# A change to a kernel

A Trainium2 kernel in raw Bass. Each change is traced through the code before it is run; then its result is given, and at the end why.

## The inputs

From the reference program:

~~~python
kernel_name = 'mk_prb_d1_jaxref_r8_c2b5ee'
~~~

The reference program's inputs, by name, type and shape:

~~~text
L0_attn_x: float32 [16, 256, 128]
L0_attn_Wq: float32 [128, 128]
L0_attn_bq: float32 [128]
L0_attn_Wk: float32 [128, 128]
L0_attn_bk: float32 [128]
L0_attn_Wv: float32 [128, 128]
L0_attn_bv: float32 [128]
L0_attn_Wq2: float32 [128, 128]
L0_attn_bq2: float32 [128]
L0_attn_Wk2: float32 [128, 128]
L0_attn_bk2: float32 [128]
L0_attn_Wv2: float32 [128, 128]
L0_attn_bv2: float32 [128]
L0_attn_Wo: float32 [128, 128]
L0_attn_bo: float32 [128]
L0_attn_gamma: float32 [128]
L0_attn_beta: float32 [128]
L0_ffn_wg: float32 [64, 128]
L0_ffn_shared_w1: float32 [768, 128]
L0_ffn_shared_w2: float32 [128, 384]
L0_ffn_expert_w1: float32 [64, 768, 128]
L0_ffn_expert_w2: float32 [64, 128, 384]
~~~

## The kernel

This version passes the check below. Parts that the changes do not touch are left out, as marked.

~~~python
import concourse.bass as bass
from concourse import mybir
from contextlib import ExitStack
def at_least(engine, semaphore, count):
    if count > 0:
        engine.wait_ge(semaphore, count)
def block_kernel(nc, x, weights_d, vectors_d, shared_w, expert_w, const_d, out):
    fp32, fp16, bf16, i32 = mybir.dt.float32, mybir.dt.float16, mybir.dt.bfloat16, mybir.dt.int32
    ALU, ACT, AX = mybir.AluOpType, mybir.ActivationFunctionType, mybir.AxisListType
    P = 128
    B, L, D = x.shape
    T = B * L
    NT = T // P
    TB = L // P
    E = expert_w.shape[0]
    M = 4
    NG = E // M
    CAP, TOPK = 160, 8
    REST = CAP - P
    FC = expert_w.shape[2] // P // 3
    ROW = D + E
    H, DH = 16, D // 16
    EPS_LN, EPS_ATT, EPS_QK = 1e-5, 1e-3, 1e-6
    LOW = -3.0e38
    BEHIND = 22
    RB = 4
    NR = NT // RB
    HALF = NT // 2
    WARM = 18
    ROUTED, LATE = 4, 8
    EARLY = NT - NG - LATE
    assert NG == B and M * NT == P and P + REST == CAP and EARLY == 8
    pieces = [(0, 8), (8, 16), (16, 24), (24, 28), (28, 32)]
    gated = pieces[:3] + [(24, 32)]
    ups = [('s', s) for s in range(EARLY)]
    for g in range(NG):
        ups += [('e', g, 0), ('e', g, 1), ('e', g, 2)]
        ups += [('s', EARLY + g), ('e', g, 3)] if g < NG - 1 else [('e', g, 3), ('s', EARLY + g)]
    ups += [('s', s) for s in range(NT - LATE, NT)]
    up_at = {u: n for n, u in enumerate(ups)}
    downs = [('s', s) for s in range(ROUTED)] + [('fold',), ('fold bias',)] + [('s', s) for s in range(ROUTED, EARLY)]
    for g in range(NG):
        downs += [('e', g - 1, 3)] * (g > 0)
        downs += [('e', g, 0), ('e', g, 1), ('e', g, 2)]
        downs += [('e', g, 3)] * (g == NG - 1) + [('s', EARLY + g)]
    downs += [('s', s) for s in range(NT - LATE, NT)]
    down_at = {u: n for n, u in enumerate(downs)}
    x_uses = [('rows', r) for r in range(NR)] + [('table', 0), ('table', 1), ('first', 0), ('second', 0)]
    a_uses = [('counts', r) for r in range(NR)] + [('table', 0), ('table', 1)]
    q_uses = [('logits', r) for r in range(NR)]
    v_uses = [('first counts',)]
# ... lines 52 to 57 left out
    x_at, a_at, q_at, v_at = ({u: n for n, u in enumerate(uses)} for uses in (x_uses, a_uses, q_uses, v_uses))
# ... lines 59 to 62 left out
    adds_to = {u: max(n, 1) % 2 for n, u in enumerate(scatters)}
    def of_pool(t):
        return t >= 2 * RB and t % RB == RB - 1
    def normalised(end):
        pools = sum(of_pool(t) for t in range(end))
        return end - pools, pools
    BY_PE = (4, 5)
    finals = (0, 1, 2, 3, 6, 7, 4, 5)
    QUAD = 4
    ctx = ExitStack()
    with ctx:
        def sb(name, shape, dt=fp32):
            return ctx.enter_context(nc.sbuf_tensor(name, shape, dt))
        def sem(name):
            return ctx.enter_context(nc.semaphore(name))
        def dram(name, shape, dt=fp32):
            return nc.dram_tensor(name, shape, dt, kind="Internal").ap()
# ... lines 80 to 84 left out
        def const(width):
            nonlocal k
            k += width
            return cpack[:, k - width:k]
        ident, upper_f, before_f = const(P), const(P), const(P)
        earlier, head = const(P), const(P)
# ... lines 91 to 110 left out
        shw = sb("shw", [P, 9 * P])
        x_sb = sb("x_sb", [P, NT, D])
# ... lines 113 to 141 left out
        acs = sb("acs", [P, 2, FC, P])
        with ExitStack() as routing:
            diag = routing.enter_context(nc.sbuf_tensor("diag", [P, NT * (P + 1)], bf16))
            step = routing.enter_context(nc.sbuf_tensor("step", [P, NT, M, NT], bf16))
# ... lines 146 to 158 left out
        bank = [ctx.enter_context(nc.psum_tensor(f"bank{i}", [P, 512], fp32)) for i in range(8)]
        Y, X, A, AQ, AV = bank[3:8]
# ... lines 161 to 172 left out
        acc_in = [[sem(f"acc_in{k}_{h}") for h in range(M)] for k in range(2)]
        out_sem = sem("out_done")
# ... lines 175 to 187 left out
        x_full, x_done, a_full, a_done, q_full, q_done, v_full, v_done, y_full, y_done = (sem(n) for n in
            ("x_full", "x_done", "a_full", "a_done", "q_full", "q_done", "v_full", "v_done", "y_full", "y_done"))
        h2_full, h1_full, si_done, ac_done = sem("h2_full"), sem("h1_full"), sem("silu_done"), sem("act_done")
        xr_done, wr_step, wrest_done = sem("rest_rows_copied"), sem("wrest_step"), sem("wrest_done")
        vrep_ready, dup_step, idxr_ready = sem("vrep_ready"), sem("dup_step"), sem("idx_rest_ready")
        eu_ready, f_ready, qk_ready, qks_step, rq_ready = (sem(n) for n in
            ("eu_ready", "f_ready", "qk_product", "qks_step", "rq_ready"))
        y_stat, y_aggr, var2_ready, rstd2_ready, yg_ready, res_done = (sem(n) for n in
            ("y_stat", "y_aggr", "var2_ready", "rstd2_ready", "yg_ready", "res_done"))
        std2_ready, last_ready = sem("std2_ready"), sem("last_rstd2_ready")
        sum_done, sums_full, fin_done = sem("sum_done"), sem("sums_full"), sem("fin_done")
        block = ctx.enter_context(nc.Block())
        xr = x.rearrange("b (j p) d -> p (b j) d", p=P)
        xng_x = xng[0:T, 0:D].rearrange("(p n) d -> p n d", n=NT)
        xng_g = xng[0:T, D:ROW].rearrange("(p n) d -> p n d", n=NT)
        acc_n = [a[0:T, :].rearrange("(p n) d -> p n d", n=NT) for a in acc]
        out_n = out[0:T, :].rearrange("(n p) d -> p n d", p=P)
        def tiles(r):
            return slice(RB * r, RB * r + RB)
        def wait_normalised(engine, end):
            by_act, by_pool = normalised(end)
            engine.wait_ge(xn_ready, by_act)
            at_least(engine, xp_ready, by_pool)
        def h_view(n, which, width):
            return bank[(2 * n + 2 - which) % 3][:, 0:FC * width].rearrange("p (c n) -> p c n", c=FC)
        N_ACC = -(-((T + P) * D // P) // 1024)
        NA = NT // M
        def acc_back(k, r):
            h = RB * r // NA
            return ew[k][h][:, 0:NA * D].rearrange("p (n d) -> p n d", d=D)[:, RB * r - NA * h:RB * r - NA * h + RB, :]
        @block.sync
        def _(sp):
            def x_block(r):
                first = RB // 2 if r == 0 else 0
                sp.dma_start(x_sb[:, RB * r + first:RB * r + RB, :], xr[:, RB * r + first:RB * r + RB, :]).then_inc(x_in[r], 16)
            def up_weights(g, m):
                sp.dma_start(ew[g % 2][m][:, 0:6 * P], expert_w[M * g + m, :, 0:6 * P]).then_inc(w_in[g % 2][m], 16)
            def down_weights(g, m):
                sp.dma_start(ew[g % 2][m][:, 6 * P:], expert_w[M * g + m, :, 6 * P:]).then_inc(wd_in[g % 2][m], 16)
# ... lines 227 to 244 left out
            def fill(i, k):
                flat = acc[i].rearrange("(p r) d -> p (r d)", p=P)
                n = min(1024, flat.shape[1] - k)
                sp.dma_start(flat[:, k:k + n], (betas, zeros)[i][:, 0:n]).then_inc(acc_set[i], 16)
# ... lines 249 to 254 left out
            def cum_store(r):
                sp.wait_ge(a_done, a_at['counts', r] + 1)
                sp.dma_start(cum_d[:, tiles(r), :], cum[:, r % 4, :, :]).then_inc(cum_out[r], 16)
            def gates_store(h):
                sp.wait_ge(gw_ready, h + 1)
                n = slice(*gated[h])
                sp.dma_start(xng_g[:, n, :], lg[:, n, :]).then_inc(gw_out, 16)
# ... lines 262 to 281 left out
            for k in range(0, 1024 * N_ACC, 1024):
                sp.wait_ge(h1_full, up_at['e', 0, min(k // 1024, 2)] + 1)
                fill(0, k)
                if k == 0:
                    counts_in(3)
            for g in range(NG - 1):
                sp.wait_ge(h1_full, up_at['e', g, 0] + 1)
                up_weights(g + 1, 0)
                if g + 4 < NG:
                    counts_in(g + 4)
                sp.wait_ge(h1_full, up_at['e', g, 1] + 1)
                up_weights(g + 1, 1)
                if g > 0:
                    sp.wait_ge(a_full, a_at['rest', g - 1] + 1)
                down_weights(g + 1, 0)
                sp.wait_ge(h1_full, up_at['e', g, 2] + 1)
                up_weights(g + 1, 2)
                sp.wait_ge(y_full, down_at['e', g, 1] + 1)
                down_weights(g + 1, 1)
                sp.wait_ge(h1_full, up_at['s', EARLY + g] + 1)
                up_weights(g + 1, 3)
                sp.wait_ge(h1_full, up_at['e', g, 3] + 1)
                down_weights(g + 1, 2)
                sp.wait_ge(y_full, down_at['e', g, 2] + 1)
                down_weights(g + 1, 3)
            def acc_landed(k):
                sp.wait_ge(a_full, a_at['rest', NG - 2 + k] + 1)
                for g, m in [u for u in scatters if adds_to[u] == k][-M - 1:]:
                    sp.wait_ge(s_sc[m], 16 * (g + 1))
            def acc_load(k, h):
                n = slice(NA * h, NA * h + NA)
                sp.dma_start(ew[k][h][:, 0:NA * D].rearrange("p (n d) -> p n d", d=D), acc_n[k][:, n, :]).then_inc(acc_in[k][h], 16)
            acc_landed(0)
            acc_load(0, 0)
            acc_load(0, 1)
            acc_landed(1)
            acc_load(0, 2)
            acc_load(0, 3)
            for h in range(M):
                acc_load(1, h)
            for k in range(0, NR, 2):
                sp.wait_ge(fin_done, k + 1)
                sp.dma_start(out_n[:, tiles(finals[k]), :], x_sb[:, tiles(finals[k]), :]).then_inc(out_sem, 16)
            sp.wait_ge(out_sem, 16 * NR)
        @block.gpsimd
        def _(pool):
            pool.memset(half[:, :], -0.5).then_inc(half_set, 1)
            pool.memset(step[:, :, :, :].rearrange("p i m j -> p (i m j)").bitcast(fp32), 1.0 + 127 / 2 ** 16).then_inc(step_set, 1)
            pool.memset(mask[:, 0, :], 0.0).then_inc(step_set, 1)
            def rstd_of(n, k):
                pool.wait_ge(var_ready, 2 * k + 2)
                pool.tensor_tensor(rstd[:, n], var[:, n], half[:, 0:n.stop - n.start], ALU.pow).then_inc(rstd_ready, 1)
                pool.wait_ge(rstd_ready, k + 1)
                pool.tensor_tensor(nb[:, n], negm[:, n], rstd[:, n], ALU.mult).then_inc(nb_ready, 1)
            def row_rstd(r):
                rstd_of(tiles(r), r + 1)
            def normalise(r):
                t = RB * r + RB - 1
                pool.wait_ge(nb_ready, r + 2)
                pool.tensor_scalar(xn[:, t, :], x_sb[:, t, :], rstd[:, t:t + 1], nb[:, t:t + 1], ALU.mult, ALU.add).then_inc(xp_ready, 1)
            def clear(k):
                n = NT * (P + 1) // 3
                pool.memset(diag[:, n * k:n * k + n].bitcast(fp32), 0.0).then_inc(diag_set, 1)
# ... lines 345 to 356 left out
            def tile_bases():
                pool.wait_ge(bounds_done, 1)
                pool.tensor_tensor(jb[:, :, 0:M, 1], base.unsqueeze(2).to_broadcast([P, NG, M]),
                                   block4[:, :].unsqueeze(1).to_broadcast([P, NG, M]), ALU.mult).then_inc(jb_done, 1)
                pool.tensor_copy(jb[:, :, M, 1], base).then_inc(jb_done, 1)
# ... lines 362 to 427 left out
            def scatter(g, m):
# ... lines 429 to 441 left out
                pool.indirect_dma_start(out=acc[adds_to[g, m]],
                                        out_offset=bass.IndirectOffsetOnAxis(ap=idx, axis=0),
                                        in_=src, in_offset=None, compute_op=ALU.add).then_inc(s_sc[m], 16)
            for g in range(2):
                for m in (M, 0, 1, 2, 3):
# ... lines 447 to 464 left out
                    gather(g + 2, 2)
            for m in (3, M):
                scatter(NG - 1, m)
            n = slice(TB * (B - 1), TB * B)
            pool.wait_ge(var2_ready, B)
            pool.tensor_tensor(rstd2[:, n], var2[:, n], half[:, 0:TB], ALU.pow).then_inc(last_ready, 1)
        @block.scalar
        def _(act):
            def load_silu():
                act.activation(scrap[:, 0:1], half[:, 0:1], ACT.Silu)
            def load_exp():
                act.activation(scrap[:, 1:2], half[:, 0:1], ACT.Exp)
            def normalise(r):
                for t in range(RB * r, RB * r + RB - of_pool(RB * r + RB - 1)):
                    act.wait_ge(nb_ready, r + 1 + (t >= RB // 2))
                    act.activation(xn[:, t, :], x_sb[:, t, :], ACT.Identity, scale=rstd[:, t:t + 1], bias=nb[:, t:t + 1]).then_inc(xn_ready, 1)
            def rows_copy(r):
                act.wait_ge(x_full, x_at['rows', r] + 1)
                act.activation(xT[:, r * RB * P:(r + 1) * RB * P], X[:, :], ACT.Copy).then_inc(x_done, 1)
            def logits_copy(r):
                act.wait_ge(q_full, q_at['logits', r] + 1)
                act.activation(lg[:, tiles(r), :].rearrange("p j e -> p (j e)"), AQ[:, 0:RB * E], ACT.Copy).then_inc(q_done, 1)
            def cum_copy(r):
                act.wait_ge(a_full, a_at['counts', r] + 1)
                if r > 3:
                    act.wait_ge(cum_out[r - 4], 16)
                act.activation(cum[:, r % 4, :, :].rearrange("e j t -> e (j t)"), A[0:E, :], ACT.Copy).then_inc(a_done, 1)
            def silu(unit):
                n = up_at[unit]
                width = P if unit[0] == 's' else CAP
                act.wait_ge(h2_full, n + 1)
                act.activation(si[:, n % 2, :, 0:width], h_view(n, 2, width), ACT.Silu).then_inc(si_done, 1)
# ... lines 497 to 502 left out
            def narrow_copy(q):
                act.wait_ge(x_full, x_at['table', q] + 1)
                at_least(act, v_ready, q - 1)
                act.activation(nar[:, :], X[:, 0:P + 2 * (M + 1)], ACT.Copy).then_inc(x_done, 1)
# ... lines 507 to 516 left out
            def second_copy():
                act.wait_ge(x_full, x_at['second', 0] + 1)
                act.activation(xe[:, 0, 1, 0:P], X[:, 2 * P:3 * P], ACT.Copy).then_inc(x_done, 1)
            def pair_copy(g):
                act.wait_ge(x_full, x_at['pair', g] + 1)
                act.activation(xe[:, g % 2, 2:4, 0:P], X[:, 0:2 * P].rearrange("p (m r) -> p m r", m=2), ACT.Copy).then_inc(x_done, 1)
            def y_copy(g, m):
                act.wait_ge(y_full, down_at['e', g, m] + 1)
                at_least(act, s_sc[m], 16 * g)
                act.activation(ys[:, m, :], Y[:, 0:P], ACT.Copy,
                               scale=gath[:, g % 2, m, D + M * g + m:D + M * g + m + 1]).then_inc(y_done, 1)
            def rest_copy(g):
                act.wait_ge(wrest_done, g + 1)
                act.wait_ge(a_full, a_at['rest', g] + 1)
                act.activation(ys[:, M, :], A[:, 0:P], ACT.Copy, scale=wrest[:, g % 2:g % 2 + 1]).then_inc(a_done, 1)
            def sum_copy(g):
                act.wait_ge(a_full, a_at['sum', g] + 1)
                at_least(act, s_sc[M], 16 * g)
                act.activation(ys[:, M + 1, :], A[:, 0:P], ACT.Copy).then_inc(a_done, 1)
# ... lines 536 to 542 left out
            def values_copy(a):
                act.wait_ge(v_full, v_at['values', a] + 1)
                if a > 0:
                    act.wait_ge(q_full, q_at['out', a - 1] + 1)
                act.activation(vT[:, :], AV[:, 0:L], ACT.Identity, bias=bvc[:, 0:1]).then_inc(v_done, 1)
# ... lines 548 to 604 left out
            for g in range(NG):
# ... lines 606 to 625 left out
                if g > 0:
                    sum_copy(g - 1)
                y_copy(g, 1)
                if g == NG - 1:
                    silu(('e', g, 3))
                    y_copy(g, 2)
                silu(('s', EARLY + g))
                if g + 3 < NG:
                    narrow_copy(g + 3)
                if g < NG - 1:
                    silu(('e', g, 3))
                    out_copy(g + 1)
                    y_copy(g, 2)
# ... lines 639 to 642 left out
            y_copy(NG - 1, 3)
            rest_copy(NG - 1)
            sum_copy(NG - 1)
            for s in range(NT - LATE, NT):
                silu(('s', s))
            for k in range(1, NR, 2):
                act.wait_ge(fin_done, k + 1)
                act.dma_start(out_n[:, tiles(finals[k]), :], x_sb[:, tiles(finals[k]), :]).then_inc(out_sem, 16)
        @block.vector
        def _(dve):
            dve.memset(ones[:, :], 1.0).then_inc(ones_set, 1)
            def statistics_of(n):
                for t in range(n.start, n.stop):
                    dve.bn_stats(st[:, t, :], x_sb[:, t, :]).then_inc(stat_d, 1)
                dve.wait_ge(stat_d, n.stop)
                for t in range(n.start, n.stop):
                    dve.bn_aggr(mv[:, t, :], st[:, t, :]).then_inc(aggr_d, 1)
                dve.wait_ge(aggr_d, n.stop)
                dve.tensor_scalar(var[:, n], mv[:, n, 1], EPS_LN, None, ALU.add).then_inc(var_ready, 1)
                dve.tensor_scalar(negm[:, n], mv[:, n, 0], -1.0, None, ALU.mult).then_inc(var_ready, 1)
            def statistics(r):
                dve.wait_ge(x_in[r], 16)
                statistics_of(tiles(r))
            def shared_mul(s):
                n = up_at['s', s]
                dve.wait_ge(si_done, n + 1)
                dve.wait_ge(h1_full, n + 1)
                if s > 1:
                    dve.wait_ge(y_full, down_at['s', s - 2] + 1)
                dve.tensor_tensor(acs[:, s % 2, :, :], si[:, n % 2, :, 0:P], h_view(n, 1, P), ALU.mult).then_inc(ac_done, 1)
            def expert_mul(g, m):
                n = up_at['e', g, m]
                dve.wait_ge(si_done, n + 1)
                dve.wait_ge(h1_full, n + 1)
                if g > 1:
                    dve.wait_ge(a_full, a_at['rest', g - 2] + 1)
                dve.tensor_tensor(ac[:, g % 2, m, :, :], si[:, n % 2, :, :], h_view(n, 1, CAP), ALU.mult).then_inc(ac_done, 1)
            def shared_add(s):
                dve.wait_ge(y_full, down_at['s', s] + 1)
                wait_normalised(dve, s + 1)
                if s >= BEHIND:
                    dve.wait_ge(res_done, s + 1)
                dve.tensor_tensor(x_sb[:, s, :], x_sb[:, s, :], Y[:, 0:P], ALU.add).then_inc(y_done, 1)
            def shared_add4(s):
                dve.wait_ge(y_full, down_at['s', s + RB - 1] + 1)
                wait_normalised(dve, s + RB)
                n = slice(s, s + RB)
                dve.tensor_tensor(x_sb[:, n, :], x_sb[:, n, :], Y[:, :].rearrange("p (j d) -> p j d", d=D), ALU.add).then_inc(y_done, RB)
            def largest(r):
                dve.wait_ge(q_done, q_at['logits', r] + 1)
                for t in range(RB * r, RB * r + RB):
                    dve.max(top[:, t, :], lg[:, t, :]).then_inc(top_ready, 1)
            def chosen(r):
# ... lines 696 to 699 left out
                dve.tensor_scalar(mask[:, RB * r + 1:RB * r + RB + 1, :].rearrange("p n e -> p (n e)"), left[:, :, :].rearrange("p n e -> p (n e)"),
                                  LOW / 3, None, ALU.is_lt, ALU.add, accum_out=unused[:, r:r + 1]).then_inc(mask_ready, 1)
            def diagonal(first, end):
                dve.wait_ge(mask_ready, end // RB)
                dve.wait_ge(diag_set, 3)
                dve.tensor_scalar(diag[:, :].rearrange("p (n k) -> p n k", k=P + 1)[:, first:end, 0:P].rearrange("p n (m j) -> p n m j", m=M)[:, :, :, 0],
                                  mask[:, first + 1:end + 1, 0:M], 1.0, None, ALU.mult, ALU.add, accum_out=unused[:, NR + 1:NR + 2]).then_inc(diag_ready, 1)
            def weights_of(h):
                n = slice(*gated[h])
                dve.wait_ge(etop_ready, h + 1 + (h == 3))
                dve.tensor_reduce(tsum[:, n], topm[:, n, :], AX.X, ALU.add).then_inc(tsum_ready, 1)
                dve.wait_ge(tsum_ready, h + 1)
                dve.reciprocal(wt[:, n], tsum[:, n]).then_inc(wt_ready, 1)
# ... lines 713 to 739 left out
            def narrow(q):
                part = X if q == 0 else nar
                return part[:, 0:P], part[:, P:P + 2 * (M + 1)].rearrange("p (k a) -> p k a", a=2)
# ... lines 743 to 788 left out
            def rest_same(g):
                dve.wait_ge(a_full, a_at['same', g] + 1)
                dve.tensor_scalar(eq[:, g % 2, :], A[:, 0:P], float(T // 2), v_rest[:, g:g + 1], ALU.add, ALU.is_equal).then_inc(a_done, 1)
            def rest_first(g):
                dve.wait_ge(a_done, a_at['same', g] + 1)
                dve.scalar_tensor_tensor(dup_t[:, :], eq[:, g % 2, :], 1.0, earlier[:, :], ALU.mult, ALU.mult, accum_out=dup[:, 0:1]).then_inc(dup_step, 1)
                dve.wait_ge(dup_step, 3 * g + 1)
                dve.tensor_scalar(first_[:, :], dup[:, :], 0.5, None, ALU.is_lt).then_inc(dup_step, 1)
                dve.wait_ge(dup_step, 3 * g + 2)
                dve.scalar_tensor_tensor(vr[:, :], v_rest[:, g:g + 1], cols[:, 5:6], first_[:, :], ALU.subtract, ALU.mult).then_inc(dup_step, 1)
                dve.wait_ge(dup_step, 3 * g + 3)
                if g > 1:
                    dve.wait_ge(s_sc[M], 16 * (g - 1))
                dve.tensor_scalar(idx_r[:, g % 2:g % 2 + 1], vr[:, :], cols[:, 5:6], None, ALU.add).then_inc(idxr_ready, 1)
# ... lines 803 to 818 left out
            def qk_product(a):
                dve.wait_ge(f_ready, a + 1)
                dve.tensor_tensor(qk[:, :, :], f[:, :, 0:D], f[:, :, D:2 * D], ALU.mult).then_inc(qk_ready, 1)
            def qk_sum(a):
                dve.wait_ge(qk_ready, a + 1)
                dve.tensor_reduce(qks[:, :, :], qk[:, :, :].rearrange("p j (h d) -> p j h d", h=H), AX.X, ALU.add).then_inc(qks_step, 1)
# ... lines 825 to 829 left out
            def heads(a):
                dve.wait_ge(v_full, v_at['kq', a] + 1)
                if a > 0:
                    dve.wait_ge(q_full, q_at['out', a - 1] + 1)
                dve.tensor_tensor(S_s[:, :].rearrange("p (i d) -> p i d", i=M), AV[:, 0:32].unsqueeze(1).to_broadcast([P, M, 32]),
                                  head.rearrange("p (i d) -> p i d", i=M), ALU.mult).then_inc(v_done, 1)
            def attention_scale(a):
                dve.wait_ge(q_full, q_at['out', a] + 1)
                dve.wait_ge(rq_ready, a + 1)
                if a > 0:
                    dve.wait_ge(v_full, v_at['out T', a - 1] + 1)
                dve.tensor_tensor(o_s[:, :, :].rearrange("p j (h d) -> p (j h) d", h=H),
                                  AQ[:, 0:TB * D].rearrange("p (n d) -> p n d", d=DH),
                                  rq[:, :, :].rearrange("p j h -> p (j h)").unsqueeze(2).to_broadcast([P, TB * H, DH]),
                                  ALU.mult).then_inc(q_done, 1)
# ... lines 845 to 850 left out
            def attention_y(a):
                n = slice(TB * a, TB * a + TB)
                dve.wait_ge(q_full, q_at['project', a] + 1)
                dve.wait_ge(xb_ready, a + 1)
                dve.tensor_tensor(xn[:, n, :], AQ[:, 0:TB * D].rearrange("p (j n) -> p j n", j=TB), xn[:, n, :], ALU.add).then_inc(q_done, 1)
            def attention_stats(a):
                n = slice(TB * a, TB * a + TB)
                dve.wait_ge(q_done, q_at['project', a] + 1)
                for j in range(TB):
                    dve.bn_stats(st2[:, j, :], xn[:, TB * a + j, :]).then_inc(y_stat, 1)
                dve.wait_ge(y_stat, TB * (a + 1))
                for j in range(TB):
                    dve.bn_aggr(mv2[:, TB * a + j, :], st2[:, j, :]).then_inc(y_aggr, 1)
                dve.wait_ge(y_aggr, TB * (a + 1))
                dve.tensor_scalar(var2[:, n], mv2[:, n, 1], EPS_ATT, None, ALU.add).then_inc(var2_ready, 1)
            def finish(a):
                if a % QUAD == 0:
                    n = slice(TB * a, TB * min(a + QUAD, B - 1))
                    dve.wait_ge(std2_ready, a // QUAD + 1)
                    dve.reciprocal(rstd2[:, n], rstd2[:, n]).then_inc(rstd2_ready, 1)
                if a < B - 1:
                    dve.wait_ge(rstd2_ready, a // QUAD + 1)
                else:
                    dve.wait_ge(last_ready, 1)
                at_least(dve, res_done, TB * a)
                for j in range(TB):
                    t = TB * a + j
                    dve.scalar_tensor_tensor(yg[:, j, :], xn[:, t, :], mv2[:, t, 0:1], gamma_b, ALU.subtract, ALU.mult).then_inc(yg_ready, 1)
                dve.wait_ge(yg_ready, TB * (a + 1))
                if TB * a < BEHIND:
                    dve.wait_ge(y_done, down_at['s', min(TB * a + TB, BEHIND) - 1] + 1)
                for j in range(TB):
                    t = TB * a + j
                    dve.scalar_tensor_tensor(x_sb[:, t, :], yg[:, j, :], rstd2[:, t:t + 1], x_sb[:, t, :], ALU.mult, ALU.add).then_inc(res_done, 1)
# ... lines 885 to 930 left out
            for g in range(NG):
# ... lines 932 to 959 left out
                    qk_inverse(a)
                    if a > 1:
                        offset(a)
                if a < B:
                    heads(a)
                expert_mul(g, 2)
                rest_same(g)
                rest_first(g)
                if g == NG - 1:
                    expert_mul(g, 3)
                shared_mul(EARLY + g)
                if a < B:
                    attention_scale(a)
                if g == NG - 2:
                    finish(g - QUAD + 1)
                if g + 3 < NG:
                    table_compare(g + 3)
                if g < NG - 1:
                    expert_mul(g, 3)
                if g + 3 < NG:
                    table_tokens(g + 3)
                if a < B:
                    attention_y(a)
                if g == NG - 1:
                    finish(NG - 3)
                shared_add(EARLY + g)
                if g == 0:
                    attention_stats(0)
                if a < B:
                    attention_stats(a)
            def add_first(r):
                dve.wait_ge(acc_in[0][RB * r // NA], 16)
                dve.wait_ge(res_done, RB * (r + 1))
                dve.wait_ge(y_done, down_at['s', RB * r + RB - 1] + 1)
                dve.tensor_tensor(x_sb[:, tiles(r), :], x_sb[:, tiles(r), :], acc_back(0, r), ALU.add).then_inc(sum_done, 1)
            def add_second(r):
                dve.wait_ge(acc_in[1][RB * r // NA], 16)
                dve.wait_ge(sum_done, [k for k in finals if k not in BY_PE].index(r) + 1)
                dve.tensor_tensor(x_sb[:, tiles(r), :], x_sb[:, tiles(r), :], acc_back(1, r), ALU.add).then_inc(fin_done, 1)
            def add_sums(k):
                r = BY_PE[k]
                dve.wait_ge(sums_full, k + 1)
                dve.wait_ge(res_done, RB * (r + 1))
                dve.wait_ge(y_done, down_at['s', RB * r + RB - 1] + 1)
                dve.tensor_tensor(x_sb[:, tiles(r), :], x_sb[:, tiles(r), :], (X, A)[k][:, :].rearrange("p (n d) -> p n d", d=D), ALU.add).then_inc(fin_done, 1)
            finish(NG - 2)
            for s in range(24, 27):
                shared_mul(s)
                if s == 26:
                    finish(NG - 1)
                shared_add(s)
            shared_mul(27)
            add_first(0)
            add_first(1)
            shared_add(27)
            shared_mul(28)
            add_first(2)
            add_first(3)
            shared_add(28)
            shared_mul(29)
            add_first(6)
            shared_add(29)
            shared_mul(30)
            add_second(0)
            add_second(1)
            shared_add(30)
            shared_mul(31)
            add_second(2)
            add_second(3)
            shared_add(31)
            add_first(7)
            add_second(6)
            add_second(7)
            add_sums(0)
            add_sums(1)
        @block.tensor
        def _(pe):
            def rows_up(r):
                at_least(pe, x_done, x_at['rows', r])
                for j in range(RB):
                    if r == 0 or j == 0:
                        wait_normalised(pe, j + 1 if r == 0 else RB * (r + 1))
                    last = pe.transpose(X[:, j * P:(j + 1) * P], xn[:, RB * r + j, :], ident)
                last.then_inc(x_full, 1)
            def logits(r):
                pe.wait_ge(x_done, x_at['rows', r] + 1)
                if r == 0:
                    pe.wait_ge(s_wg, 16)
# ... lines 1048 to 1072 left out
            def fold_weights():
                pe.wait_ge(y_done, down_at['fold',])
                pe.matmul(Y[:, 0:D], wqT_s, w2_s[:, 0, :], start=True, stop=True)
                pe.matmul(Y[:, D:2 * D], wkT_s, w2_s[:, 1, :], start=True, stop=True)
                pe.matmul(Y[:, 2 * D:3 * D], wvT_s, w2_s[:, 2, :], start=True, stop=True).then_inc(y_full, 1)
            def fold_bias():
                pe.wait_ge(brep_done, 4)
                pe.wait_ge(y_done, down_at['fold bias',])
                for k in range(2):
                    pe.matmul(Y[:, k * D:(k + 1) * D], brep[:, k, :], w2_s[:, k, :], start=True, stop=True)
                pe.matmul(Y[:, 2 * D:2 * D + 1], w2_s[:, 2, :], bcol[:, 2:3], start=True, stop=True).then_inc(y_full, 1)
            def shared_up(s, halves=(1, 0)):
                n = up_at['s', s]
                pe.wait_ge(x_done, x_at['rows', s // RB] + 1)
                for half_ in halves:
                    if half_ == 1:
                        at_least(pe, ac_done, n - 1)
                    else:
                        at_least(pe, si_done, n)
                    for c in range(FC):
                        k = half_ * FC + c
                        last = pe.matmul(h_view(n, half_ + 1, P)[:, c, :], shw[:, k * P:(k + 1) * P], xT[:, s * P:(s + 1) * P],
                                         start=True, stop=True)
                    last.then_inc(h2_full if half_ else h1_full, 1)
            def shared_down(s):
                early = s < EARLY
                k = s % RB if early else 0
                pe.wait_ge(ac_done, up_at['s', s] + 1)
                at_least(pe, y_done, down_at['s', s - k])
                for c in range(FC):
                    last = pe.matmul(Y[:, k * P:(k + 1) * P], acs[:, s % 2, c, :], shw[:, (2 * FC + c) * P:(2 * FC + c + 1) * P],
                                     start=(c == 0), stop=(c == FC - 1))
                last.then_inc(y_full, 1)
            def table(q):
                pe.wait_ge(a_done, a_at['table', q])
                if q == 0:
                    pe.wait_ge(cum0_done, 1)
                pe.wait_ge(hot_step, 3 * q + 4)
                pe.wait_ge(x_done, x_at['table', q])
                if q > 0:
                    pe.wait_ge(cumB_in[q % 3], 16 * (M + 1) * (q // 3 + (q % 3 > 0)))
                rows_ = ohr[:, :, :].rearrange("p m r -> p (m r)")
                within = cum0[:, :] if q == 0 else cumL[:, q % 3, :]
                pe.matmul(X[:, 0:P], rows_, within, start=True, stop=True)
                if q == 0:
                    pe.wait_ge(jb_done, 4)
                pe.matmul(X[:, P:P + 8], oh[:, 0:P], jb[:, q, 0:M, :].rearrange("p m a -> p (m a)"), start=True, stop=True)
                pe.matmul(X[:, P + 8:P + 10], rows_, jb[:, q, M, :], start=True, stop=True).then_inc(x_full, 1)
                if q == 0:
                    for m in range(M):
                        last = pe.matmul(A[:, m * P:(m + 1) * P], ohm[:, m, :], cum0[:, :], start=True, stop=True)
                else:
                    last = pe.matmul(A[:, :], oh[:, 0:P], cumB[:, q % 3, :, :].rearrange("p m t -> p (m t)"), start=True, stop=True)
                last.then_inc(a_full, 1)
            def first_rows(g):
                p = g % 2
                pe.wait_ge(x_done, x_at['first', g])
                for k, m in enumerate((M, 0, 1) if g > 0 else (M, 0)):
                    pe.wait_ge(g_in[p][m], 16 * (g // 2) + 16)
                    last = pe.transpose(X[:, k * P:(k + 1) * P], gath[:, p, m, 0:D], ident)
                last.then_inc(x_full, 1)
            def second_rows():
                pe.wait_ge(x_done, x_at['second', 0])
                pe.wait_ge(g_in[0][1], 16)
                pe.transpose(X[:, 2 * P:3 * P], gath[:, 0, 1, 0:D], ident).then_inc(x_full, 1)
# ... lines 1138 to 1161 left out
            def down(g, m):
                pe.wait_ge(ac_done, up_at['e', g, m] + 1)
                pe.wait_ge(y_done, down_at['e', g, m])
                pe.wait_ge(wd_in[g % 2][m], 16 * (g // 2) + 16)
                for c in range(FC):
                    last = pe.matmul(Y[:, 0:P], ac[:, g % 2, m, c, 0:P], ew[g % 2][m][:, (6 + c) * P:(7 + c) * P],
                                     start=(c == 0), stop=(c == FC - 1))
                last.then_inc(y_full, 1)
            def down_rest(g):
                pe.wait_ge(a_done, a_at['rest', g])
                for c in range(FC):
                    for m in range(M):
                        last = pe.matmul(A[32 * m:32 * m + 32, 0:P], ac[:, g % 2, m, c, P:CAP], ew[g % 2][m][:, (6 + c) * P:(7 + c) * P],
                                         start=(c == 0), stop=(c == FC - 1))
                last.then_inc(a_full, 1)
            def rest_sum(g):
                pe.wait_ge(a_done, a_at['sum', g])
                pe.matmul(A[:, 0:P], eq[:, g % 2, :], ys[:, M, :], start=True, stop=True).then_inc(a_full, 1)
            def rest_turn(g):
                pe.wait_ge(vrep_ready, g + 1)
                pe.wait_ge(a_done, a_at['same', g])
                if g == 0:
                    pe.wait_ge(brep_done, 2)
                pe.matmul(A[:, 0:P], vrep[:, :], ident16[:, :], start=True, stop=True).then_inc(a_full, 1)
# ... lines 1186 to 1196 left out
            def values(a):
                pe.wait_ge(v_done, v_at['values', a])
                pe.matmul(AV[:, 0:L], wqkv[:, 2 * D:3 * D], xT[:, a * L:(a + 1) * L], start=True, stop=True).then_inc(v_full, 1)
# ... lines 1200 to 1207 left out
            def attention_out(a):
                pe.wait_ge(v_done, v_at['kq', a] + 1)
                pe.wait_ge(q_done, q_at['out', a])
                for j in range(TB):
                    last = pe.matmul(AQ[:, j * D:(j + 1) * D], vT[:, j * P:(j + 1) * P], S_s[:, :], start=True, stop=True)
                last.then_inc(q_full, 1)
# ... lines 1214 to 1219 left out
            def out_projection(a):
                pe.wait_ge(v_done, v_at['out T', a] + 1)
                pe.wait_ge(q_done, q_at['project', a])
                for j in range(TB):
                    last = pe.matmul(AQ[:, j * D:(j + 1) * D], oT_s[:, j * P:(j + 1) * P], wo_s, start=True, stop=True)
                last.then_inc(q_full, 1)
# ... lines 1226 to 1278 left out
            for g in range(NG):
# ... lines 1280 to 1299 left out
                    keys_queries(a)
                down(g, 0)
                up(g, 2)
                if g > 0:
                    rest_sum(g - 1)
                down(g, 1)
                if g < NG - 1:
                    shared_up(EARLY + g, (1,))
                    rest_turn(g)
                    shared_up(EARLY + g, (0,))
                    attention_out(a)
                else:
                    rest_turn(g)
                if g + 3 < NG:
                    table(g + 3)
                up(g, 3)
                if a < B:
                    out_T(a)
                down(g, 2)
                if g + 1 < NG:
                    first_rows(g + 1)
                    out_projection(a)
                    shared_down(EARLY + g)
            shared_up(EARLY + NG - 1)
            down(NG - 1, 3)
            down_rest(NG - 1)
            shared_down(EARLY + NG - 1)
            rest_sum(NG - 1)
            shared_up(NT - LATE)
            for s in range(NT - LATE + 1, NT):
                shared_up(s)
                shared_down(s - 1)
            shared_down(NT - 1)
            pe.wait_ge(x_done, x_at['pair', NG - 1] + 1)
            pe.wait_ge(a_done, a_at['sum', NG - 1] + 1)
            for i in range(2):
                for k, r in enumerate(BY_PE):
                    pe.wait_ge(acc_in[i][RB * r // NA], 16)
                    last = pe.matmul((X, A)[k][:, :], ident, acc_back(i, r).rearrange("p n d -> p (n d)"), start=(i == 0), stop=(i == 1))
                    if i == 1:
                        last.then_inc(sums_full, 1)
def kernel(**inputs):
    import numpy as _np
    import concourse.bacc as _bacc
    from concourse import mybir as _mybir
    from concourse.bass_utils import run_bass_kernel_spmd as _run
    a = {n: _np.asarray(v) for n, v in inputs.items()}
    P, M = 128, 4
    x = a['L0_attn_x']
    B, L, D = x.shape
    NT = B * L // P
    def packed(w1, w2):
        up = _np.swapaxes(w1, -1, -2)
        down = _np.swapaxes(w2, -1, -2)
        c = down.shape[-2] // P
        down = down.reshape(down.shape[:-2] + (c, P, D))
        down = _np.swapaxes(down, -3, -2).reshape(down.shape[:-3] + (P, c * D))
        return _np.concatenate([up, down], axis=-1)
    def layer(n):
        return a['L0_attn_' + n]
    arrays = {'x': x}
    arrays['weights'] = _np.concatenate(
        [layer('Wq').T, layer('Wk').T, layer('Wv').T, layer('Wq2'), layer('Wk2'), layer('Wv2'), layer('Wo'),
         a['L0_ffn_wg'].T] + [layer(n)[:, None] for n in ('bq', 'bk', 'bv', 'bv2')], axis=1)
    arrays['vectors'] = _np.concatenate([layer(n) for n in ('bq2', 'bk2', 'bo', 'gamma', 'beta')])
    arrays['shared_w'] = packed(a['L0_ffn_shared_w1'], a['L0_ffn_shared_w2'])
    arrays['expert_w'] = packed(a['L0_ffn_expert_w1'], a['L0_ffn_expert_w2'])
    p = _np.arange(P)
    row, col = p[:, None], p[None, :]
    rest = P + p % 32
    cols = _np.stack([p, p, p, p, rest, B * L + p, B * L + p + P, -_np.ones(P)], axis=1)
    block4 = (row // 32 == _np.arange(M)[None, :])
    jrow = _np.concatenate([block4 * (row % 32 + 1), row % 32 + 1], axis=1)
    constants = [
        row == col,
        row <= col,
        (row // 32 == col // 32) & (row < col),
        col < row,
        row // 8 == col // 8,
        _np.broadcast_to(_np.arange(160)[None, :], (P, 160)),
        cols, block4, jrow]
    arrays['constants'] = _np.concatenate(constants, axis=1).astype(_np.float32)
    nc = _bacc.Bacc("TRN2", target_bir_lowering=False, num_devices=1)
    given, args = {}, []
    for n, v in arrays.items():
        v = _np.ascontiguousarray(v)
        given[f"in_{n}"] = v
        args.append(nc.dram_tensor(f"in_{n}", v.shape, _mybir.dt.from_np(v.dtype), kind="ExternalInput").ap())
    args.append(nc.dram_tensor("out_0", (B * L + P, D), _mybir.dt.float32, kind="ExternalOutput").ap())
    block_kernel(nc, *args)
    r = _run(nc, [given], core_ids=[0])
    return r.results[0]["out_0"][:B * L].reshape(B, L, D)
~~~

## The check

Each version is built for the chip and then run in the instruction-level simulator with its race detector on. The run must end, and the outputs must be finite and agree with the reference within bounds. A version can fail by a data race, a semaphore race, a deadlock, NaN or inf, wrong values, a read of memory that it has not written, or a refusal by the build. The simulator fills memory that was never written with NaN and refuses most reads of bytes that still belong to an earlier tile. The race detector takes semaphore waits and drains, with what follows from them, as order. Queue order serves between TensorE's matmuls and transposes, except in the row-tile case below; on another engine it does not order a compute instruction's write after an earlier compute instruction's read, whatever the distance. It also counts as data races, when nothing orders them, two engines on one PSUM bank and 32-partition quadrant, reads included; two matmuls from different row tiles of one tiling mode into one bank and quadrant; and two Pool instructions in which different Q7 cores both read or both write the same 16 partitions, the cores being counted from each operand's start partition. A wait on an engine's compute instruction covers its earlier compute instructions. Most reads of SBUF or PSUM bytes last written under another tensor's name are refused, padding included.

## Change 1, to the kernel above

~~~diff
--- before.py
+++ after.py
@@ -22,27 +22,30 @@
     H, DH = 16, D // 16
     EPS_LN, EPS_ATT, EPS_QK = 1e-5, 1e-3, 1e-6
     LOW = -3.0e38
-    BEHIND = 22
+    BEHIND = 21
     RB = 4
     NR = NT // RB
     HALF = NT // 2
     WARM = 18
-    ROUTED, LATE = 4, 8
-    EARLY = NT - NG - LATE
-    assert NG == B and M * NT == P and P + REST == CAP and EARLY == 8
+    ROUTED, EARLY, LATE = 4, 8, 10
+    assert NG == B and M * NT == P and P + REST == CAP
+    unit = {g: EARLY + g for g in range(NG - 3)}
+    unit[NG - 1] = EARLY + NG - 3
+    assert EARLY + len(unit) + LATE == NT
     pieces = [(0, 8), (8, 16), (16, 24), (24, 28), (28, 32)]
     gated = pieces[:3] + [(24, 32)]
     ups = [('s', s) for s in range(EARLY)]
     for g in range(NG):
         ups += [('e', g, 0), ('e', g, 1), ('e', g, 2)]
-        ups += [('s', EARLY + g), ('e', g, 3)] if g < NG - 1 else [('e', g, 3), ('s', EARLY + g)]
+        ups += [('s', unit[g]), ('e', g, 3)] if g in unit and g < NG - 1 else [('e', g, 3)]
+    ups += [('s', unit[NG - 1])]
     ups += [('s', s) for s in range(NT - LATE, NT)]
     up_at = {u: n for n, u in enumerate(ups)}
     downs = [('s', s) for s in range(ROUTED)] + [('fold',), ('fold bias',)] + [('s', s) for s in range(ROUTED, EARLY)]
     for g in range(NG):
         downs += [('e', g - 1, 3)] * (g > 0)
         downs += [('e', g, 0), ('e', g, 1), ('e', g, 2)]
-        downs += [('e', g, 3)] * (g == NG - 1) + [('s', EARLY + g)]
+        downs += [('e', g, 3)] * (g == NG - 1) + [('s', unit.get(g))] * (g in unit)
     downs += [('s', s) for s in range(NT - LATE, NT)]
     down_at = {u: n for n, u in enumerate(downs)}
     x_uses = [('rows', r) for r in range(NR)] + [('table', 0), ('table', 1), ('first', 0), ('second', 0)]
@@ -66,8 +69,6 @@
     def normalised(end):
         pools = sum(of_pool(t) for t in range(end))
         return end - pools, pools
-    BY_PE = (4, 5)
-    finals = (0, 1, 2, 3, 6, 7, 4, 5)
     QUAD = 4
     ctx = ExitStack()
     with ctx:
@@ -195,7 +196,7 @@
         y_stat, y_aggr, var2_ready, rstd2_ready, yg_ready, res_done = (sem(n) for n in
             ("y_stat", "y_aggr", "var2_ready", "rstd2_ready", "yg_ready", "res_done"))
         std2_ready, last_ready = sem("std2_ready"), sem("last_rstd2_ready")
-        sum_done, sums_full, fin_done = sem("sum_done"), sem("sums_full"), sem("fin_done")
+        sum_done, both_done, fin_done = sem("first_added"), sem("accumulators_added"), sem("fin_done")
         block = ctx.enter_context(nc.Block())
         xr = x.rearrange("b (j p) d -> p (b j) d", p=P)
         xng_x = xng[0:T, 0:D].rearrange("(p n) d -> p n d", n=NT)
@@ -298,7 +299,7 @@
                 up_weights(g + 1, 2)
                 sp.wait_ge(y_full, down_at['e', g, 1] + 1)
                 down_weights(g + 1, 1)
-                sp.wait_ge(h1_full, up_at['s', EARLY + g] + 1)
+                sp.wait_ge(h1_full, up_at['s', unit[g]] + 1 if g in unit else up_at['e', g, 2] + 1)
                 up_weights(g + 1, 3)
                 sp.wait_ge(h1_full, up_at['e', g, 3] + 1)
                 down_weights(g + 1, 2)
@@ -312,17 +313,17 @@
                 n = slice(NA * h, NA * h + NA)
                 sp.dma_start(ew[k][h][:, 0:NA * D].rearrange("p (n d) -> p n d", d=D), acc_n[k][:, n, :]).then_inc(acc_in[k][h], 16)
             acc_landed(0)
-            acc_load(0, 0)
-            acc_load(0, 1)
+            for h in range(M):
+                acc_load(0, h)
             acc_landed(1)
-            acc_load(0, 2)
-            acc_load(0, 3)
             for h in range(M):
                 acc_load(1, h)
             for k in range(0, NR, 2):
                 sp.wait_ge(fin_done, k + 1)
-                sp.dma_start(out_n[:, tiles(finals[k]), :], x_sb[:, tiles(finals[k]), :]).then_inc(out_sem, 16)
-            sp.wait_ge(out_sem, 16 * NR)
+                sp.dma_start(out_n[:, tiles(k), :], x_sb[:, tiles(k), :]).then_inc(out_sem, 16)
+            sp.wait_ge(y_done, down_at['s', NT - 1] + 1)
+            sp.dma_start(out_n[:, NT - 1:NT, :], x_sb[:, NT - 1:NT, :]).then_inc(out_sem, 16)
+            sp.wait_ge(out_sem, 16 * (NR + 1))
         @block.gpsimd
         def _(pool):
             pool.memset(half[:, :], -0.5).then_inc(half_set, 1)
@@ -468,6 +469,15 @@
             n = slice(TB * (B - 1), TB * B)
             pool.wait_ge(var2_ready, B)
             pool.tensor_tensor(rstd2[:, n], var2[:, n], half[:, 0:TB], ALU.pow).then_inc(last_ready, 1)
+            for r in range(4):
+                pool.wait_ge(acc_in[0][RB * r // NA], 16)
+                pool.wait_ge(res_done, RB * (r + 1))
+                pool.wait_ge(y_done, down_at['s', RB * r + RB - 1] + 1)
+                pool.tensor_tensor(x_sb[:, tiles(r), :], x_sb[:, tiles(r), :], acc_back(0, r), ALU.add).then_inc(sum_done, 1)
+            for r in range(4, NR):
+                pool.wait_ge(acc_in[0][RB * r // NA], 16)
+                pool.wait_ge(acc_in[1][RB * r // NA], 16)
+                pool.tensor_tensor(acc_back(0, r), acc_back(0, r), acc_back(1, r), ALU.add).then_inc(both_done, 1)
         @block.scalar
         def _(act):
             def load_silu():
@@ -629,7 +639,8 @@
                 if g == NG - 1:
                     silu(('e', g, 3))
                     y_copy(g, 2)
-                silu(('s', EARLY + g))
+                if g in unit:
+                    silu(('s', unit[g]))
                 if g + 3 < NG:
                     narrow_copy(g + 3)
                 if g < NG - 1:
@@ -646,8 +657,9 @@
             for s in range(NT - LATE, NT):
                 silu(('s', s))
             for k in range(1, NR, 2):
+                n = slice(RB * k, min(RB * k + RB, NT - 1))
                 act.wait_ge(fin_done, k + 1)
-                act.dma_start(out_n[:, tiles(finals[k]), :], x_sb[:, tiles(finals[k]), :]).then_inc(out_sem, 16)
+                act.dma_start(out_n[:, n, :], x_sb[:, n, :]).then_inc(out_sem, 16)
         @block.vector
         def _(dve):
             dve.memset(ones[:, :], 1.0).then_inc(ones_set, 1)
@@ -682,7 +694,10 @@
                 wait_normalised(dve, s + 1)
                 if s >= BEHIND:
                     dve.wait_ge(res_done, s + 1)
-                dve.tensor_tensor(x_sb[:, s, :], x_sb[:, s, :], Y[:, 0:P], ALU.add).then_inc(y_done, 1)
+                if s == NT - 1:
+                    dve.wait_ge(fin_done, NR)
+                where = X if s >= NT - LATE and s % 2 == 1 else Y
+                dve.tensor_tensor(x_sb[:, s, :], x_sb[:, s, :], where[:, 0:P], ALU.add).then_inc(y_done, 1)
             def shared_add4(s):
                 dve.wait_ge(y_full, down_at['s', s + RB - 1] + 1)
                 wait_normalised(dve, s + RB)
@@ -963,12 +978,15 @@
                 if a < B:
                     heads(a)
                 expert_mul(g, 2)
+                if a < B and g not in unit:
+                    attention_scale(a)
                 rest_same(g)
                 rest_first(g)
                 if g == NG - 1:
                     expert_mul(g, 3)
-                shared_mul(EARLY + g)
-                if a < B:
+                if g in unit:
+                    shared_mul(unit[g])
+                if a < B and g in unit:
                     attention_scale(a)
                 if g == NG - 2:
                     finish(g - QUAD + 1)
@@ -982,56 +1000,43 @@
                     attention_y(a)
                 if g == NG - 1:
                     finish(NG - 3)
-                shared_add(EARLY + g)
+                if g in unit:
+                    shared_add(unit[g])
                 if g == 0:
                     attention_stats(0)
                 if a < B:
                     attention_stats(a)
-            def add_first(r):
-                dve.wait_ge(acc_in[0][RB * r // NA], 16)
-                dve.wait_ge(res_done, RB * (r + 1))
-                dve.wait_ge(y_done, down_at['s', RB * r + RB - 1] + 1)
-                dve.tensor_tensor(x_sb[:, tiles(r), :], x_sb[:, tiles(r), :], acc_back(0, r), ALU.add).then_inc(sum_done, 1)
             def add_second(r):
                 dve.wait_ge(acc_in[1][RB * r // NA], 16)
-                dve.wait_ge(sum_done, [k for k in finals if k not in BY_PE].index(r) + 1)
+                dve.wait_ge(sum_done, r + 1)
                 dve.tensor_tensor(x_sb[:, tiles(r), :], x_sb[:, tiles(r), :], acc_back(1, r), ALU.add).then_inc(fin_done, 1)
-            def add_sums(k):
-                r = BY_PE[k]
-                dve.wait_ge(sums_full, k + 1)
+            def add_both(r):
+                dve.wait_ge(both_done, r - 3)
                 dve.wait_ge(res_done, RB * (r + 1))
-                dve.wait_ge(y_done, down_at['s', RB * r + RB - 1] + 1)
-                dve.tensor_tensor(x_sb[:, tiles(r), :], x_sb[:, tiles(r), :], (X, A)[k][:, :].rearrange("p (n d) -> p n d", d=D), ALU.add).then_inc(fin_done, 1)
+                dve.wait_ge(y_done, down_at['s', min(RB * r + RB, NT - 1) - 1] + 1)
+                dve.tensor_tensor(x_sb[:, tiles(r), :], x_sb[:, tiles(r), :], acc_back(0, r), ALU.add).then_inc(fin_done, 1)
             finish(NG - 2)
-            for s in range(24, 27):
+            for s in range(NT - LATE, 28):
                 shared_mul(s)
-                if s == 26:
+                if s == 24:
                     finish(NG - 1)
                 shared_add(s)
-            shared_mul(27)
-            add_first(0)
-            add_first(1)
-            shared_add(27)
             shared_mul(28)
-            add_first(2)
-            add_first(3)
+            add_second(0)
+            add_second(1)
             shared_add(28)
             shared_mul(29)
-            add_first(6)
-            shared_add(29)
-            shared_mul(30)
-            add_second(0)
-            add_second(1)
-            shared_add(30)
-            shared_mul(31)
             add_second(2)
             add_second(3)
+            shared_mul(30)
+            add_both(4)
+            shared_add(29)
+            shared_mul(31)
+            add_both(5)
+            shared_add(30)
+            add_both(6)
+            add_both(7)
             shared_add(31)
-            add_first(7)
-            add_second(6)
-            add_second(7)
-            add_sums(0)
-            add_sums(1)
         @block.tensor
         def _(pe):
             def rows_up(r):
@@ -1095,12 +1100,15 @@
                                          start=True, stop=True)
                     last.then_inc(h2_full if half_ else h1_full, 1)
             def shared_down(s):
-                early = s < EARLY
+                early, late = s < EARLY, s >= NT - LATE
                 k = s % RB if early else 0
+                where = X if late and s % 2 == 1 else Y
                 pe.wait_ge(ac_done, up_at['s', s] + 1)
-                at_least(pe, y_done, down_at['s', s - k])
+                if s == NT - LATE + 1:
+                    pe.wait_ge(x_done, x_at['pair', NG - 1] + 1)
+                at_least(pe, y_done, down_at['s', s - k] if early else down_at['s', s] - (s > NT - LATE))
                 for c in range(FC):
-                    last = pe.matmul(Y[:, k * P:(k + 1) * P], acs[:, s % 2, c, :], shw[:, (2 * FC + c) * P:(2 * FC + c + 1) * P],
+                    last = pe.matmul(where[:, k * P:(k + 1) * P], acs[:, s % 2, c, :], shw[:, (2 * FC + c) * P:(2 * FC + c + 1) * P],
                                      start=(c == 0), stop=(c == FC - 1))
                 last.then_inc(y_full, 1)
             def table(q):
@@ -1303,12 +1311,15 @@
                 if g > 0:
                     rest_sum(g - 1)
                 down(g, 1)
-                if g < NG - 1:
-                    shared_up(EARLY + g, (1,))
+                if g == NG - 1:
                     rest_turn(g)
-                    shared_up(EARLY + g, (0,))
+                elif g in unit:
+                    shared_up(unit[g], (1,))
+                    rest_turn(g)
+                    shared_up(unit[g], (0,))
                     attention_out(a)
                 else:
+                    attention_out(a)
                     rest_turn(g)
                 if g + 3 < NG:
                     table(g + 3)
@@ -1319,25 +1330,21 @@
                 if g + 1 < NG:
                     first_rows(g + 1)
                     out_projection(a)
-                    shared_down(EARLY + g)
-            shared_up(EARLY + NG - 1)
+                    if g in unit:
+                        shared_down(unit[g])
+            shared_up(unit[NG - 1])
             down(NG - 1, 3)
             down_rest(NG - 1)
-            shared_down(EARLY + NG - 1)
+            shared_down(unit[NG - 1])
             rest_sum(NG - 1)
             shared_up(NT - LATE)
-            for s in range(NT - LATE + 1, NT):
+            for s in range(NT - LATE + 1, NT - 2):
                 shared_up(s)
                 shared_down(s - 1)
-            shared_down(NT - 1)
-            pe.wait_ge(x_done, x_at['pair', NG - 1] + 1)
-            pe.wait_ge(a_done, a_at['sum', NG - 1] + 1)
-            for i in range(2):
-                for k, r in enumerate(BY_PE):
-                    pe.wait_ge(acc_in[i][RB * r // NA], 16)
-                    last = pe.matmul((X, A)[k][:, :], ident, acc_back(i, r).rearrange("p n d -> p (n d)"), start=(i == 0), stop=(i == 1))
-                    if i == 1:
-                        last.then_inc(sums_full, 1)
+            shared_up(NT - 2)
+            shared_up(NT - 1)
+            for s in range(NT - 3, NT):
+                shared_down(s)
 def kernel(**inputs):
     import numpy as _np
     import concourse.bacc as _bacc
~~~

### Trace

1. Hunks in order.
- Constants: BEHIND 22 to 21, LATE 8 to 10, new dict `unit`; the lists `ups` and `downs` are rebuilt.
- `BY_PE` and `finals` go; `sums_full` is replaced by `both_done`.
- SP: another wait before `up_weights(g + 1, 3)`; all four `acc_load(0, h)` precede `acc_landed(1)`; outputs go in order 0..7, plus one DMA for tile 31.
- Pool: eight new adds, on `x_sb` for r<4 and on `ew[0]` for r>=4.
- ACT: `silu` of a unit is conditional; the last output is cut to tiles 28..30.
- DVE: `shared_add` reads X or Y; `attention_scale` moves for g not in `unit`; the tail is rewritten.
- PE: late odd `shared_down` uses X; `attention_out` goes before `rest_turn` for two groups; the PE sums are gone.

2. Sizes. M*NT==P gives NT=32, and the old EARLY==8 gives NG=B=16, so TB=2. `unit` maps 0..12 to 8..20 and 15 to 21. Late units are 22..31, and 8+14+10=32, so the assertion holds.

3. Do `ups` and `downs` match the queues? For g=5, PE issues up(5,2), shared_up(13), up(5,3), as listed. For g=13 the list has e0,e1,e2,e3, and PE skips the shared unit. For g=15 it is e0..e3 and then s21; PE runs `shared_up(unit[NG - 1])` after the loop. ACT's and DVE's printed orders agree. On the down side, g=13 ends at e(13,2), and e(13,3) opens g=14. After e(15,3) comes s21, as PE issues `down(NG - 1, 3)`, `shared_down(unit[NG - 1])`. Counts and queues agree.

4. H banks with adjacent e2,e3. h2 of n is in bank 2n%3, last used by h1 of n-2; `ac_done >= n-1` covers that multiply. h1 of n shares a bank with h2 of n-1; `si_done >= n` covers it. The arithmetic depends on n only, so dropping units leaves it intact. The `si` slot n%2 is freed by the multiply n-2, which h2_full implies.

5. SP weights. For g=13, `up_at['e', g, 2] + 1` guards ew[0][3], whose up part was last read by up(12,3). That matmul precedes up(13,2) on PE, so the wait covers it. Could acc_load(0,2) or (0,3) hit live weights? `acc_landed(0)` waits for `a_at['rest', 14]`; down_rest(14) reads all four ew[0][m] and is the group's last reader by the same convention that the weight loads rest on. The placement of down(14,3) is left out. The load is 8*128 columns of 9*128, within the tile.

6. attention_scale for g=13, a=14. DVE: heads, expert_mul(13,2), attention_scale(14), rest_same(13). PE: down(13,1), attention_out(14), rest_turn(13), up(13,3). attention_out needs heads and an earlier q_done; attention_scale needs that output and `rq_ready`. Does attention_out or anything before it need rest_same(13)? No printed line does: rest_turn follows attention_out, and `rest_same` then waits for rest_turn. The producer of `rq_ready` is in left-out lines and cannot be judged. A and AQ are different banks, and each bank's own use order is unchanged. No cycle on the printed lines.

7. BEHIND=21. finish(10) handles t=20,21: 20<21, so it waits for y_done of s=min(22,21)-1=20, which DVE adds in g=12. Tile 21 receives the attention first, and `shared_add(21)` waits for res_done>=22. Should finish wait for s=21 it would be stuck for good, since DVE itself adds 21 only in g=15, but `min(TB * a + TB, BEHIND) - 1` is 20. finish(11) has 22>=21 and takes no y wait. The tile-21 write against ACT's normalise read is ordered through PE's wait_normalised before the rows that feed attention.

8. Late Y/X alternation. s=22 uses Y and waits y_done>=down_at[22], everything earlier. s=23 uses X, after x_done of ('pair',15), X's earlier last user. s=24 uses Y with y_done>=down_at[24]-1, so add(22) is done. s=31 uses X with add(29) done. In this stretch only DVE increments y_done, in s order, so the counts name one addition each. DVE reads one bank while PE writes the other; no PSUM collision as the Trainium skill's PSUM page describes.

9. Tail deadlock check. PE: up29, down28, up30, up31, down29, down30, down31. DVE: mul28, add_second 0,1, add28, mul29, add_second 2,3, mul30, add_both4, add29, mul31, add_both5, add30, add_both6,7, add31.
- up30 needs ac through 28; up31 needs mul29. Both are available without later adds.
- mul30 needs y_full of 28, mul31 that of 29; down29 needs add27. Satisfied.
- down31 needs add29, which precedes mul31 on DVE. Satisfied.
- finish(15) before add24 needs last_ready; Pool issues that before its new waits, and scatter(15,M) needs sum_copy(15), which precedes silu(22) on ACT, with rest_sum(15) preceding shared_up(22) on PE.
All the waits can be met.

10. Pool adds. For r=3: tiles 12..15 wait res_done>=16 and y_done of s=15, so DVE has finished both additions there; DVE next touches them at `add_second`, after sum_done r+1 and acc_in[1]. For r=4..7, h is 2 or 3; both acc_in waits precede the in-place write into ew[0][h]. PE's readers of ew[0] are done before the DMA that was waited for. All operands are SBUF, legal for GpSimd, with every core on its own partitions. `add_both(r)` waits both_done r-3: 1..4, matching.

11. Ends. fin_done comes from add_second 0..3 and add_both 4..7, so value k+1 means block k. add_both(7) needs y_done of s=30, just added, and writes tiles 28..31. add31 waits `fin_done, NR`=8 and res_done>=32. ACT's k=7 DMA takes 28..30, so it does not read the tile that add31 writes. SP sends tile 31 after y_done total. Output increments: 4+4+1=9, equal to `16 * (NR + 1)`.

12. Removed parts. The `sums_full` waits leave with add_sums; the A bank has no late user. `finals` has no remaining printed use. SBUF does not grow.

13. Weighing. No fault was found. The riskiest new access is Pool's `x_sb` addition across engines, closed by `pool.wait_ge(res_done, RB * (r + 1))` with the y_done wait, and by `dve.wait_ge(sum_done, r + 1)` on return. The bank alternation is closed by `down_at['s', s] - (s > NT - LATE)`. What remains open is the left-out `rq_ready` chain and queue lines. The forecast is a pass.

Verdict before the run: it passes the check (chance of passing: 84 in 100).

### Result

The version passed the check. It also gave the right result on a Trainium2 chip.

## Why change 1 passed

A near version failed with a data race:

~~~text
PsumBankConflict: PSUM bank conflict (core 0): DVE READ(bank3) and the earlier PE WRITE(bank3) both use PSUM bank 3, partitions 0-31, and nothing orders them: the earlier instruction is PE instruction #1688 and engine DVE is only synchronized with PE instructions through #1685.
Prior Instruction I-7318 :  PE Matmult out=[dt.float32@bank3_set:[[512, 128], [1, 128]]] in=[dt.float32@shw_set+1024:[[1152, 128], [1, 128]], dt.float32@acs_set+256:[[768, 128], [1, 128]]] start_tensor_calc=False stop_tensor_calc=True tile_size=(128, 128) tile_position=(0, 0)  update:S[y_full]++1
[cut]
~~~

From that version to this one:

~~~diff
--- before.py
+++ after.py
@@ -697,6 +697,6 @@
                 if s == NT - 1:
                     dve.wait_ge(fin_done, NR)
-                k = s % 2 if s >= NT - LATE else 0
-                dve.tensor_tensor(x_sb[:, s, :], x_sb[:, s, :], Y[:, k * P:(k + 1) * P], ALU.add).then_inc(y_done, 1)
+                where = X if s >= NT - LATE and s % 2 == 1 else Y
+                dve.tensor_tensor(x_sb[:, s, :], x_sb[:, s, :], where[:, 0:P], ALU.add).then_inc(y_done, 1)
             def shared_add4(s):
                 dve.wait_ge(y_full, down_at['s', s + RB - 1] + 1)
@@ -1102,9 +1102,12 @@
             def shared_down(s):
                 early, late = s < EARLY, s >= NT - LATE
-                k = s % RB if early else s % 2 if late else 0
+                k = s % RB if early else 0
+                where = X if late and s % 2 == 1 else Y
                 pe.wait_ge(ac_done, up_at['s', s] + 1)
+                if s == NT - LATE + 1:
+                    pe.wait_ge(x_done, x_at['pair', NG - 1] + 1)
                 at_least(pe, y_done, down_at['s', s - k] if early else down_at['s', s] - (s > NT - LATE))
                 for c in range(FC):
-                    last = pe.matmul(Y[:, k * P:(k + 1) * P], acs[:, s % 2, c, :], shw[:, (2 * FC + c) * P:(2 * FC + c + 1) * P],
+                    last = pe.matmul(where[:, k * P:(k + 1) * P], acs[:, s % 2, c, :], shw[:, (2 * FC + c) * P:(2 * FC + c + 1) * P],
                                      start=(c == 0), stop=(c == FC - 1))
                 last.then_inc(y_full, 1)
~~~

The place most easily broken is the late tail, where the next shared down projection may run before the previous one has been added. The relaxed wait `down_at['s', s] - (s > NT - LATE)` only guarantees that addition s-2 is done. PE can therefore write unit s while DVE still reads unit s-1. This holds because `where = X if late and s % 2 == 1 else Y`, matched in `shared_add`, puts neighbours in different PSUM banks. Unit s-2, the last user of the same bank, is what the wait covers. X's older use is closed by `pe.wait_ge(x_done, x_at['pair', NG - 1] + 1)`.

The near version kept the relaxed wait but alternated two 128-column blocks of Y, columns 0-127 and 128-255 of its 512. Its message names a DVE read and a PE write, both in bank3, with DVE synchronized through #1685 and the write at #1688. FC is 3, so three matmuls lie beyond that point. The write starts at column 0 from `acs_set+256`, the last chunk of an even unit. Likely it is unit 30 against the addition of 29, since downs 29 and 30 are issued back to back.

The deciding rule is that two engines on one bank and quadrant need order, whatever the columns. The message shows it, and the Trainium skill's PSUM page states it for disjoint columns too.

The trace in hindsight. The forecast was right. Step 8 decided it: it followed s=22, 23, 24 and 31 through Y and X, and stated that DVE reads one bank while PE writes the other. Step 6 rested partly on left-out lines: the producer of `rq_ready`, as it said, and the definition of a, which it took as 14 for g=13 without a printed line. Step 5 left the placement of `down(14,3)` open. The pass settles those doubts for the simulator, and the right result was also seen on a Trainium2 chip.

To carry over. When a change lets PE write one unit ahead of the DVE read by relaxing a semaphore count, check that neighbouring units lie in different PSUM banks, not merely different columns, and that the count still covers the last reader of the same bank.
